# A change to a kernel

A Trainium2 kernel in raw Bass. Each change is traced through the code before it is run; then its result is given, and at the end why.

## The inputs

From the reference program:

~~~python
kernel_name = 'mk_xattn_ffn_d2_seqx_r8_65e5ba'
~~~

The reference program's inputs, by name, type and shape:

~~~text
x: float32 [128, 64, 128]
ctx_2048: float32 [128, 64, 256]
mask_BxS2_fk1: float32 [128, 64]
mask_BxS2_if0: int32 [128, 64]
L0_xattn_W_src: float32 [256, 256]
L0_xattn_b_src: float32 [256]
L0_xattn_W_tgt: float32 [128, 128]
L0_xattn_b_tgt: float32 [128]
L0_xattn_W_out: float32 [128, 256]
L0_xattn_b_out: float32 [128]
L0_ffn_router_w: float32 [128, 8]
L0_ffn_router_b: float32 [8]
L0_ffn_up_w: float32 [8, 128, 512]
L0_ffn_up_b: float32 [8, 512]
L0_ffn_down_w: float32 [8, 512, 128]
L0_ffn_down_b: float32 [8, 128]
L0_ffn_sh_up_w: float32 [128, 512]
L0_ffn_sh_up_b: float32 [512]
L0_ffn_sh_down_w: float32 [512, 128]
L0_ffn_sh_down_b: float32 [128]
L1_xattn_W_in: float32 [128, 128]
L1_xattn_b_in: float32 [128]
L1_xattn_g_res: float32 [128]
L1_xattn_g_init: float32 [256]
L1_ffn_expert_embeddings: float32 [8, 128]
L1_ffn_first_linear: float32 [8, 256, 128]
L1_ffn_second_linear: float32 [8, 128, 256]
~~~

## The kernel

This version passes the check below. Parts that the changes do not touch are left out, as marked.

~~~python
from contextlib import ExitStack
import numpy as np
import concourse.bass as bass
from concourse import mybir
F32 = mybir.dt.float32
BF16 = mybir.dt.bfloat16
I32 = mybir.dt.int32
U32 = mybir.dt.uint32
ALU = mybir.AluOpType
ACT = mybir.ActivationFunctionType
AX = mybir.AxisListType
P = 128
BATCH, SEQ, H, CTX = 128, 64, 128, 256
TOKENS = BATCH * SEQ
TILES = TOKENS // P
HEADS, HEAD_DIM = 8, 16
PAIRS = HEADS // 2
E0, F0 = 8, 512
# ... lines 19 to 21 left out
BLOCK = 256
BLOCKS = 2 * TOKENS // BLOCK + E0
SLOTS = BLOCKS * BLOCK
WIDE = 512
RING = 4
SCALE = HEAD_DIM ** -0.5
# ... lines 28 to 32 left out
C_ID, C_DECAY, C_BEFORE, C_ONES, C_PART, C_ROW, C_HALF, C_IND, C_IOTA, C_KEEP = 0, 128, 256, 384, 512, 513, 514, 516, 644, 772
C_COLS = C_KEEP + TILES * E0
W_UP, W_DOWN, W_UPB, W_DNB = 0, F0, 2 * F0, 2 * F0 + CHUNKS0
W_COLS = W_DNB + H
def constants():
# ... lines 38 to 47 left out
    for j in range(2):
        c[:, C_HALF + j] = (i // HEAD_DIM) % 2 == j
# ... lines 50 to 52 left out
    c[:, C_KEEP:] = (np.arange(TILES * E0) % TILES != 0)
    return c
def at_least(eng, sem, n):
    if isinstance(n, int) and n <= 0:
        return
    eng.wait_ge(sem, n)
def wait_alone(eng, sem, n, met, at):
    if isinstance(n, int) and n <= 0:
        return
    if not isinstance(n, int):
        n = eng.to_reg(n)
    eng.wait_ge(met, at)
    eng.wait_ge(sem, n)
def slot_wait(t, u, each):
    return each * (t // RING + 1) if isinstance(t, int) else (t - u) * (each // RING) + each
def tile_of(a, t):
    if isinstance(t, int):
        return a[:, t, :]
    return a[:, bass.ds(t, 1), :].rearrange("p a c -> p (a c)")
# ... lines 72 to 83 left out
def least(n, most):
    return min(n, most) if isinstance(n, int) else n
def exists(t):
    return not isinstance(t, int) or 0 <= t < TILES
# ... lines 88 to 96 left out
def attention_phase(nc, io, keep):
    X, XN, XNT, LOG, C = keep["X"], keep["XN"], keep["XNT"], keep["LOG"], keep["C"]
    with ExitStack() as ctx:
# ... lines 100 to 112 left out
        wo = sb("a_wo", [P, 2 * P])
        rw = sb("a_rw", [P, E0])
        cols = sb("a_cols", [P, 3])
        rows = sb("a_rows", [P, P + E0])
        ind = sb("a_ind", [2, P], BF16)
        eps = sb("a_eps", [P, 2])
        stat = sb("a_stat", [P, RING, 6])
        stat2 = sb("a_stat2", [P, RING, 6])
        mv = sb("a_mv", [P, RING, 2, 2])
        ve = sb("a_ve", [P, RING, 2])
        rstd = sb("a_rstd", [P, RING, 2])
        xn = sb("a_xn", [P, RING, P])
        xn2 = sb("a_xn2", [P, RING, P])
        xT = sb("a_xT", [P, RING, 2, P])
        qT = sb("a_qT", [P, 2, P])
        kT = sb("a_kT", [P, 2, 2 * P])
        V = sb("a_V", [P, 2, 2, PAIRS, 2, HEAD_DIM + 1])
        top = sb("a_top", [P, 2, HEADS])
        D = sb("a_D", [P, 2, PAIRS, 2, SEQ])
        PR = sb("a_P", [P, 2, PAIRS, 2 * SEQ])
        PT = sb("a_PT", [P, 2, PAIRS, P])
        rin = sb("a_rin", [P, 2, HEADS])
        upd = sb("a_upd", [P, 2, P])
        updT = sb("a_updT", [P, 2, P])
# ... lines 137 to 147 stand in the diff
        setup = sem("a_setup")
        x_landed = [sem(f"a_x_landed{u}") for u in range(RING)]
        c_landed = [sem(f"a_c_landed{u}") for u in range(RING)]
        names = ("stat mv ve rstd xn xTp xT qkv masks halves q k v scores top shifted probs PTp PT pv rin upd updTp "
                 "updT proj xb x1 stat2 mv2 xn2 x2 lgp lg kept keptT").split()
        s = {n: sem("a_" + n) for n in names}
        n_consts = 12
        block = ctx.enter_context(nc.Block())
        @block.sync
        def _(sp):
            for dst, src in ((C, io["consts"]), (wq, io["wqT"]), (wk, io["wkT"]), (wv, io["wvT"]), (wo, io["woT"]),
                             (rw, io["L0_ffn_router_w"])):
                sp.dma_start(dst[:], src).then_inc(consts_landed, 16)
            for j, name in enumerate(("L0_xattn_b_tgt", "b_k", "b_v")):
                sp.dma_start(cols[:, j:j + 1], io[name].rearrange("(p o) -> p o", o=1)).then_inc(consts_landed, 16)
            off = 0
            for name in ("L0_xattn_b_out", "L0_ffn_router_b"):
                n = io[name].shape[0]
                sp.dma_start(rows[:, off:off + n], io[name].partition_broadcast(P)).then_inc(consts_landed, 16)
# ... lines 167 to 169 left out
            def step(t, u):
# ... lines 171 to 173 left out
                at_least(sp, s["qkv"], t - RING + 1)
# ... lines 175 to 177 left out
                sp.dma_start(tile_of(X, t), row_of(io["x_tiles"], t)).then_inc(x_landed[u], 16)
# ... lines 179 to 184 left out
        def _(pool):
            nc.gpsimd.memset(zero[:], 0.0).then_inc(zeros_out, 16)
            nc.gpsimd.memset(V[:], 0.0).then_inc(setup, 1)
            nc.gpsimd.memset(eps[:], -0.5).then_inc(setup, 1)
            nc.gpsimd.memset(half[:], 0.0).then_inc(setup, 1)
            pool.wait_ge(setup, 3)
            for b in range(2):
                for ring in range(2):
                    for j in range(2):
                        nc.gpsimd.memset(V[j * SEQ:(j + 1) * SEQ, ring, b, :, j, HEAD_DIM], 1.0).then_inc(setup, 1)
            for j in range(2):
                nc.gpsimd.memset(half[j * SEQ:(j + 1) * SEQ, j:j + 1], 1.0).then_inc(setup, 1)
            pool.wait_ge(consts_landed, 16 * (n_consts + 1))
            nc.gpsimd.tensor_copy(ind[:], C[0:2, C_IND:C_IND + P]).then_inc(setup, 1)
            pool.wait_ge(setup, 13)
            for j in range(2):
                nc.gpsimd.tensor_scalar(mvj[:, :, j], maskT[:], half[:, j:j + 1], None, ALU.mult).then_inc(setup, 1)
            pool.wait_ge(setup, 15)
            def hold(name, n):
                wait_alone(pool, s[name], n, setup, 15)
            def step(k, v):
                t, u = k, v
                if exists(t):
                    wait_alone(pool, c_landed[u], slot_wait(t, u, 48), setup, 15)
                    hold("scores", t - RING + 1)
                    nc.gpsimd.tensor_scalar(mneg[:, u, :], mpair[:, u, :], 0.0, NEG, ALU.is_equal,
# ... lines 211 to 216 stand in the diff
                    hold("mv2", least(k - 2, TILES))
                    nc.gpsimd.tensor_scalar(ve[:, v, lo:hi], mv[:, v, lo:hi, 1], LN_EPS, None,
                                            ALU.add).then_inc(s["ve"], 1)
# ... lines 220 to 232 stand in the diff
            hold("ve", 1)
            nc.gpsimd.tensor_tensor(rstd[:, RING - 1, 0:1], ve[:, RING - 1, 0:1], eps[:, 0:1],
                                    ALU.pow).then_inc(s["rstd"], 1)
            staggered(pool, step, TILES, 2 * RING, RING, peel=RING)
        @block.vector
        def _(dve):
            def stats(t, u, which, at, st, name, after):
                nc.vector.bn_stats(st[:, u, :], tile_of(X, t)).then_inc(s[name], 1)
                wait_alone(dve, s[name], t + 1, setup, 15)
                nc.vector.bn_aggr(mv[:, at, which, :], st[:, u, :]).then_inc(s[after], 1)
            def first_stats(t, u):
                if exists(t):
                    wait_alone(dve, x_landed[u], slot_wait(t, u, 16), setup, 15)
                    stats(t, u, 0, (u - 1) % RING, stat, "stat", "mv")
            dve.wait_ge(setup, 15)
            dve.wait_ge(consts_landed, 16 * (n_consts + 1))
            first_stats(0, 0)
            def step(k, v):
                w = (v - 1) % RING
                if exists(k) or exists(k - 4):
                    dve.wait_ge(s["rstd"], k + 1)
                    at_least(dve, s["xTp"], k - RING + 1)
                if exists(k):
                    nc.vector.tensor_scalar(xn[:, v, :], tile_of(X, k), mv[:, w, 0, 0:1], rstd[:, w, 0:1],
                                            ALU.subtract, ALU.mult).then_inc(s["xn"], 1)
                t, u = k - 4, v
                if exists(t):
                    at_least(dve, s["kept"], t - RING + 1)
# ... lines 261 to 273 stand in the diff
                    Sv = S[:, :, 0:2 * SEQ].rearrange("p g (j s) -> p g j s", j=2)
                    nc.vector.tensor_reduce(top[:, w, :].rearrange("p (g j) -> p g j", j=2), Sv, AX.X,
                                            ALU.max).then_inc(s["top"], 1)
                    dve.wait_ge(s["top"], t + 1)
                    at_least(dve, s["probs"], t - 1)
# ... lines 279 to 284 stand in the diff
                    dve.wait_ge(s["halves"], t + 1)
                    nc.vector.scalar_tensor_tensor(qT[:, w, :], qkv[:, 0, :], cols[:, 0:1], mrow[:, u, :],
                                                   ALU.add, ALU.mult).then_inc(s["q"], 1)
                    nc.vector.scalar_tensor_tensor(kT[:, w, :].rearrange("p (j c) -> p j c", j=2),
                                                   qkv[:, 1, :].unsqueeze(1).broadcast_to([P, 2, P]),
                                                   cols[:, 1:2], mhalf[:, u, :].rearrange("p (j c) -> p j c", j=2),
                                                   ALU.add, ALU.mult).then_inc(s["k"], 1)
                    at_least(dve, s["pv"], t - 1)
                    for b in range(2):
                        nc.vector.tensor_tensor(
                            V[:, w, b, :, :, 0:HEAD_DIM],
                            qkv[:, 2 + b, :].rearrange("p (g j d) -> p g j d", g=PAIRS, j=2),
# ... lines 297 to 317 stand in the diff
            ident = C[:, C_ID:C_ID + P]
            pe.wait_ge(consts_landed, 16 * (n_consts + 1))
            pe.wait_ge(setup, 15)
            def step(k, v):
                t, u = k, v
                if exists(t):
                    pe.wait_ge(s["xn"], t + 1)
                at_least(pe, s["updT"], least(k - 2, TILES))
                if exists(k - 4):
                    pe.wait_ge(s["xn2"], k - 3)
                    mm = nc.tensor.transpose(turned[:, 1, :], xn2[:, u, :], ident)
                if exists(t):
                    mm = nc.tensor.transpose(turned[:, 0, :], xn[:, u, :], ident)
# ... lines 331 to 337 stand in the diff
                    at_least(pe, s["v"], 2 * t)
                    for c in range(2):
                        nc.tensor.matmul(qkv[:, 1, :], wk[:, c * P:(c + 1) * P], ctxT[:, u, c, :, 0:SEQ],
                                         start=c == 0, stop=c == 1)
                    for b in range(2):
                        for c in range(2):
                            nc.tensor.matmul(qkv[:, 2 + b, :], ctxT[:, u, c, b, :], wv[:, c * P:(c + 1) * P], start=c == 0, stop=c == 1)
                    pe.wait_ge(s["xT"], t + 1)
                    nc.tensor.matmul(qkv[:, 0, :], wq[:], xT[:, u, 0, :], start=True, stop=True).then_inc(s["qkv"], 1)
                t, w = k - 1, (v - 1) % 2
                if exists(t):
                    pe.wait_ge(s["probs"], t + 1)
                    at_least(pe, s["PT"], t)
# ... lines 351 to 362 stand in the diff
                    for g in range(PAIRS):
                        r = slice(32 * g, 32 * g + 32)
                        for b in range(2):
                            keys = kT[r, w, :].rearrange("p (j b s) -> p j b s", j=2, b=2)[:, :, b, :]
                            mm = nc.tensor.matmul(S[b * SEQ:(b + 1) * SEQ, g, 0:2 * SEQ],
# ... lines 368 to 378 stand in the diff
                    pe.wait_ge(s["v"], 2 * t + 2)
                    for b in range(2):
# ... lines 381 to 400 stand in the diff
            act.wait_ge(zeros_out, 16)
            for dst in io["zeroed"]:
                act.dma_start(dst, zero[:]).then_inc(zeros_out, 16)
            act.wait_ge(consts_landed, 16 * (n_consts + 1))
            def step(k, v):
                lo, hi = 0 if exists(k) else 1, 2 if exists(k - 4) else 1
                if lo < hi:
                    act.wait_ge(s["xTp"], k + 1)
                    at_least(act, s["keptT"], least(k - 7, TILES))
# ... lines 410 to 415 stand in the diff
                    for j in range(2):
# ... lines 417 to 429 stand in the diff
                t, w = k - 2, (v - 2) % 2
                if exists(t):
                    act.wait_ge(s["updTp"], t + 1)
                    at_least(act, s["proj"], t - 1)
                    nc.scalar.activation(updT[:, w, :], turned[:, 2, :], ACT.Identity,
                                         bias=cols[:, 2:3]).then_inc(s["updT"], 1)
            staggered(act, step, TILES, 2 * RING, RING)
            act.wait_ge(zeros_out, 16 + 16 * len(io["zeroed"]))
def route(nc, dve, link, LOG, C, w, rank_ps, total_ps, pe_needs, pe_done, act_needs, act_done, second):
    TE = [P, TILES, E0]
    def over_e(a):
        return a.unsqueeze(2).broadcast_to(TE)
    iota = C[:, C_IOTA:C_IOTA + E0].unsqueeze(1).broadcast_to(TE)
    rest = LOG
    for n in range(2):
        top, hot = w["top"][:, n, :], w["hot"][:, n]
        link(nc.vector.tensor_reduce(top, rest[:], AX.X, ALU.max))
        link(nc.vector.tensor_tensor(w["a"][:], rest[:], over_e(top), ALU.is_equal))
        link(nc.vector.scalar_tensor_tensor(w["b"][:], w["a"][:], -float(E0), iota, ALU.mult, ALU.add))
        link(nc.vector.tensor_reduce(w["t"][:], w["b"][:], AX.X, ALU.min))
        link(nc.vector.tensor_tensor(hot, w["b"][:], over_e(w["t"][:]), ALU.is_equal))
        if n == 0:
            link(nc.vector.scalar_tensor_tensor(w["rest"][:], hot, NEG, LOG[:], ALU.mult, ALU.add))
# ... lines 453 to 455 left out
    else:
        link(nc.vector.tensor_tensor(w["a"][:], LOG[:], over_e(w["top"][:, 0, :]), ALU.subtract))
        link(nc.vector.tensor_tensor(w["t"][:], w["top"][:, 1, :], w["top"][:, 0, :], ALU.subtract), act_needs)
    dve.wait_ge(act_done, 1)
    if second:
        link(nc.vector.tensor_scalar(w["sum"][:], w["exp2"][:], 1.0, None, ALU.add))
        link(nc.vector.reciprocal(w["w"][:, 0, :], w["sum"][:]))
        link(nc.vector.tensor_tensor(w["w"][:, 1, :], w["exp2"][:], w["w"][:, 0, :], ALU.mult))
        link(nc.vector.tensor_scalar(w["t"][:], w["w"][:, 1, :], 0.0, None, ALU.is_gt))
        link(nc.vector.tensor_tensor(w["a"][:], w["hot"][:, 1], over_e(w["t"][:]), ALU.mult))
        link(nc.vector.tensor_tensor(w["chosen"][:], w["a"][:], w["hot"][:, 0], ALU.add), pe_needs)
    else:
        link(nc.vector.tensor_reduce(w["sum"][:], w["b"][:], AX.X, ALU.add))
        link(nc.vector.reciprocal(w["w"][:, 0, :], w["sum"][:]))
        link(nc.vector.tensor_tensor(w["w"][:, 1, :], w["exp2"][:], w["w"][:, 0, :], ALU.mult))
        link(nc.vector.tensor_tensor(w["chosen"][:], w["hot"][:, 0], w["hot"][:, 1], ALU.add), pe_needs)
    dve.wait_ge(pe_done, 1)
    link(nc.vector.tensor_tensor_scan(w["upto"][:], C[:, C_KEEP:C_KEEP + TILES * E0], total_ps[:], 0.0,
                                      ALU.mult, ALU.add))
    link(nc.vector.tensor_tensor(w["rank"][:], w["upto"][:], total_ps[:], ALU.subtract))
    link(nc.vector.tensor_tensor(w["rank"][:], w["rank"][:], rank_ps[:], ALU.add))
    rank = w["rank"][:].rearrange("p (e t) -> p e t", e=E0)
    if second:
        link(nc.vector.tensor_scalar(w["upto"][:], w["rank"][:], float(CAPACITY), float(OUT_OF_RANGE),
                                     ALU.is_ge, ALU.mult))
        link(nc.vector.tensor_tensor(w["rank"][:], w["rank"][:], w["upto"][:], ALU.add))
        link(nc.vector.tensor_scalar(w["base"][:], C[:, C_IOTA:C_IOTA + E0], float(CAPACITY), None, ALU.mult))
    else:
        count = w["upto"][:].rearrange("p (e t) -> p e t", e=E0)[:, :, TILES - 1]
        full = TOKENS // BLOCK
        link(nc.vector.tensor_scalar(w["steps"][:], C[:, C_IOTA:C_IOTA + full], float(BLOCK), None, ALU.mult))
        link(nc.vector.tensor_tensor(w["over"][:], count.unsqueeze(2).broadcast_to([P, E0, full]),
                                     w["steps"][:].unsqueeze(1).broadcast_to([P, E0, full]), ALU.is_gt))
        link(nc.vector.tensor_reduce(w["blocks"][:], w["over"][:], AX.X, ALU.add))
        link(nc.vector.tensor_tensor_scan(w["last"][:], C[:, C_ONES:C_ONES + E0], w["blocks"][:], 0.0,
                                          ALU.mult, ALU.add))
        link(nc.vector.tensor_tensor(w["first"][:], w["last"][:], w["blocks"][:], ALU.subtract))
        link(nc.vector.tensor_scalar(w["base"][:], w["first"][:], float(BLOCK), None, ALU.mult))
        one = [1, BLOCKS, E0]
        link(nc.vector.tensor_tensor(w["owns"][:], w["first"][0:1, :].unsqueeze(1).broadcast_to(one),
                                     C[0:1, C_IOTA:C_IOTA + BLOCKS].unsqueeze(2).broadcast_to(one), ALU.is_le))
        link(nc.vector.tensor_reduce(w["owner_f"][:], w["owns"][:], AX.X, ALU.add))
        link(nc.vector.tensor_scalar(w["owner"][:], w["owner_f"][:], -1.0, None, ALU.add))
    link(nc.vector.tensor_tensor(rank, rank, w["base"][:].unsqueeze(2).broadcast_to([P, E0, TILES]), ALU.add))
    for n in range(2):
        link(nc.vector.tensor_tensor(w["a"][:], w["hot"][:, n], rank.rearrange("p e t -> p t e"), ALU.mult))
        slot = w["slot_f"][:, n, :]
        link(nc.vector.tensor_reduce(slot, w["a"][:], AX.X, ALU.add))
        if second:
            weight = w["w"][:, n, :]
            link(nc.vector.tensor_scalar(w["t"][:], weight, 0.0, float(OUT_OF_RANGE), ALU.is_le, ALU.mult))
            link(nc.vector.tensor_tensor(slot, slot, w["t"][:], ALU.add))
            link(nc.vector.tensor_scalar(w["t"][:], slot, float(TOKENS), None, ALU.is_lt))
            link(nc.vector.tensor_tensor(weight, weight, w["t"][:], ALU.mult))
    return nc.vector.tensor_copy(w["slot"][:].rearrange("p t n -> p n t"), w["slot_f"][:])
def route_buffers(m, keep, tag):
    sb = m.sb
    w = {n: sb(tag + n, [P, TILES, E0]) for n in ("a", "b", "rest")}
    w.update({n: sb(tag + n, [P, E0 * TILES]) for n in ("upto", "rank")})
    w.update({n: sb(tag + n, [P, TILES]) for n in ("t", "sum", "exp2")})
    w.update({n: sb(tag + n, [P, E0]) for n in ("blocks", "last", "first", "base")})
    w.update(hot=sb(tag + "hot", [P, 2, TILES, E0]), chosen=sb(tag + "chosen", [P, TILES, E0], BF16),
             top=sb(tag + "top", [P, 2, TILES]), slot_f=sb(tag + "slot_f", [P, 2, TILES]),
             steps=sb(tag + "steps", [P, TOKENS // BLOCK]), over=sb(tag + "over", [P, E0, TOKENS // BLOCK]),
             owns=sb(tag + "owns", [1, BLOCKS, E0]), owner_f=sb(tag + "owner_f", [1, BLOCKS]),
             owner=keep["OWNER"], w=keep["W"], slot=keep["SLOT"],
             before=sb(tag + "before", [P, P], BF16), ones=sb(tag + "ones", [P, P], BF16))
    return w
def route_exps(nc, act, w, needs, done, second):
    act.wait_ge(needs, 1)
    if not second:
        nc.scalar.activation(w["b"][:], w["a"][:], ACT.Exp)
    nc.scalar.activation(w["exp2"][:], w["t"][:], ACT.Exp).then_inc(done, 1)
# ... lines 529 to 532 left out
    nc.tensor.matmul(rank_ps[:], w["before"][:], chosen, start=True, stop=True)
    nc.tensor.matmul(total_ps[:], w["ones"][:], chosen, start=True, stop=True).then_inc(done, 1)
GROUP = 4
# ... lines 536 to 538 left out
def copy_group(nc, dve, keep, rows, index, g, v, copied, sent):
    if not isinstance(g, int) or g >= 2:
        dve.wait_ge(sent[v], group_wait(g - 2, v, 32 * GROUP) if isinstance(g, int) else (g - v) * 16 * GROUP)
    nc.vector.tensor_copy(rows[:, v], tile_of(keep["XN"][:].rearrange("p (g t) c -> p g (t c)", t=GROUP), g)
                          ).then_inc(copied, 1)
    nc.vector.tensor_copy(index[:, v], tile_of(keep["SLOT"][:].rearrange("p (g t) n -> p g (t n)", t=GROUP), g)
                          ).then_inc(copied, 1)
def scatter_rows(nc, pool, rows, index, copied, sent, dst, most):
    def step(g, v):
        wait_alone(pool, copied, 2 * g + 2, copied, 2)
        for t in range(GROUP):
            for n in range(2):
                slot = index[:, v, 2 * t + n:2 * t + n + 1]
                nc.gpsimd.indirect_dma_start(dst, bass.IndirectOffsetOnAxis(ap=slot, axis=0),
                                             rows[:, v, t * P:(t + 1) * P], None, bounds_check=most - 1,
# ... lines 554 to 559 left out
def shared_phase(nc, io, keep):
    X, XNT, C = keep["X"], keep["XNT"], keep["C"]
    SUB = WIDE // P
    assert WIDE == GROUP * P
    with ExitStack() as ctx:
# ... lines 565 to 567 left out
        rows, index = sb("b_rows", [P, 2, GROUP * P]), sb("b_index", [P, 2, 2 * GROUP], U32)
# ... lines 569 to 571 left out
        G = sb("b_G", [P, 2, CHUNKS0, WIDE])
# ... lines 573 to 583 left out
        def _(sp):
            sp.dma_start(WS[:], io["shared_w"]).then_inc(s["landed"], 16)
            for e in range(E0):
                sp.dma_start(keep["WE"][:, e, :], io["expert_w"][e]).then_inc(s["experts_landed"], 16)
            sp.wait_ge(s["experts_landed"], 16 * E0)
# ... lines 589 to 593 left out
        def _(pool):
            nc.gpsimd.tensor_copy(w["before"][:], C[:, C_BEFORE:C_BEFORE + P]).then_inc(s["tables"], 1)
            nc.gpsimd.tensor_copy(w["ones"][:], C[:, C_ONES:C_ONES + P]).then_inc(s["tables"], 1)
            scatter_rows(nc, pool, rows, index, s["copied"], sent, io["xg0"], SLOTS)
# ... lines 598 to 614 left out
        def _(pe):
            pe.wait_ge(s["landed"], 32)
            xt = XNT[:].rearrange("p (g t) c -> p g (t c)", g=GROUPS)
            def step(k, v):
                if not isinstance(k, int) or k < GROUPS:
                    for c in range(CHUNKS0):
                        at_least(pe, s["gelu"], CHUNKS0 * (k - 1) + c + 1)
                        nc.tensor.matmul(hid[:, c, :], up[:, c * P:(c + 1) * P], tile_of(xt, k), start=True,
# ... lines 623 to 640 left out
        def _(dve):
# ... lines 642 to 648 left out
            route(nc, dve, link, keep["LOG"], C, w, rank_ps, total_ps, s["counts_wanted"], s["counts"],
                  s["exps_wanted"], s["exps"], second=False).then_inc(s["slots"], 1)
            dve.wait_ge(s["slots"], 1)
            for g in range(2):
                copy_group(nc, dve, keep, rows, index, g, g, s["copied"], sent)
            xv = X[:].rearrange("p (g t) c -> p g (t c)", g=GROUPS)
            dve.wait_ge(s["landed"], 32)
            def step(k, v, more):
                bias = WS[:, W_DNB:W_DNB + H].unsqueeze(1).broadcast_to([P, SUB, H])
                x4 = tile_of(xv, k)
                nc.vector.tensor_tensor(x4.rearrange("p (t c) -> p t c", t=SUB), x4.rearrange("p (t c) -> p t c", t=SUB),
                                        bias, ALU.add).then_inc(s["biased"], 1)
                dve.wait_ge(s["biased"], k + 1)
                dve.wait_ge(s["y"], k + 1)
                nc.vector.tensor_tensor(x4, x4, y[:, v, :], ALU.add).then_inc(s["added"], 1)
                if more:
                    copy_group(nc, dve, keep, rows, index, k + 2, v, s["copied"], sent)
# ... lines 666 to 673 left out
            link(nc.vector.tensor_tensor_scan(ends[:], ones, lens[:], 0.0, ALU.mult, ALU.add))
            link(nc.vector.tensor_scalar(ends[:], ends[:], -1.0, None, ALU.add))
            link(nc.vector.tensor_scalar(neg[:], ends[:], 0.0, float(SEQ), ALU.is_lt, ALU.mult))
            link(nc.vector.tensor_tensor(ends[:], ends[:], neg[:], ALU.add))
            box = [P, SEQ, PATCHES]
            link(nc.vector.tensor_tensor(hits[:], ends[:].unsqueeze(1).broadcast_to(box),
                                         C[:, C_IOTA:C_IOTA + SEQ].unsqueeze(2).broadcast_to(box), ALU.is_equal))
            link(nc.vector.tensor_reduce(mark[:], hits[:], AX.X, ALU.max))
            link(nc.vector.tensor_tensor_scan(plug[:], ones, mark[:], 0.0, ALU.mult, ALU.add))
            link(nc.vector.tensor_scalar(plug[:], plug[:], -1.0, 0.0, ALU.add, ALU.max))
            nc.vector.tensor_scalar(plug[:], plug[:], float(PATCHES - 1), C[:, C_ROW:C_ROW + 1], ALU.min,
                                    ALU.add).then_inc(s["plugged"], 1)
def experts_phase(nc, io, keep):
    C, OWNER = keep["C"], keep["OWNER"]
    SUB = BLOCK // P
    with ExitStack() as ctx:
# ... lines 690 to 692 left out
        W = sb("e_w", [P, RING, W_COLS])
        rows = sb("e_rows", [P, RING, SUB, P])
        xT = sb("e_xT", [P, 2, BLOCK])
        G = sb("e_G", [P, 2, CHUNKS0, BLOCK])
        Y = sb("e_Y", [P, RING, SUB, P])
# ... lines 698 to 700 left out
        s = {n: sem("e_" + n) for n in "w xTp xT hid gelu yp y".split()}
# ... lines 702 to 711 left out
        def _(sp):
            def step(k, v):
                if real(k):
                    at_least(sp, s["xTp"], k - RING + 1)
                    sp.dma_start(rows[:, v], blk(src, k)).then_inc(landed[v], 16)
# ... lines 717 to 724 left out
        def _(pe):
            ident = C[:, C_ID:C_ID + P]
            def step(k, v):
                if real(k):
                    pe.wait_ge(landed[v], 16 * (k // RING + 1) if isinstance(k, int) else (k - v) * 4 + 16)
                    at_least(pe, s["xT"], k - 1)
                    for n in range(SUB):
                        mm = nc.tensor.transpose(xTp[:, v % 2, n * P:(n + 1) * P], rows[:, v, n, :], ident)
                    mm.then_inc(s["xTp"], 1)
                k, v = k - 1, (v - 1) % RING
                if real(k):
                    pe.wait_ge(s["w"], k + 1)
                    pe.wait_ge(s["xT"], k + 1)
                    at_least(pe, s["gelu"], 2 * k - 2)
                    for c in range(CHUNKS0):
                        mm = nc.tensor.matmul(hid[:, v % 2, c, :], W[:, v, W_UP + c * P:W_UP + (c + 1) * P], xT[:, v % 2, :],
# ... lines 741 to 769 left out
        def _(dve):
            def step(k, v):
                if real(k):
                    dve.wait_ge(s["xTp"], k + 1)
                    at_least(dve, s["hid"], 2 * k - 2)
                    nc.vector.tensor_copy(xT[:, v % 2, :], xTp[:, v % 2, 0:BLOCK]).then_inc(s["xT"], 1)
                    at_least(dve, s["y"], k - RING + 1)
                    e = dve.value_load(OWNER[0:1, bass.ds(k, 1)], min_val=0, max_val=E0 - 1)
                    nc.vector.tensor_copy(W[:, v, :], tile_of(WE, e)).then_inc(s["w"], 1)
                k, v = k - 2, (v - 2) % RING
                if real(k):
# ... lines 781 to 783 left out
                    nc.vector.tensor_tensor(Y[:, v], yp[:, v % 2, 0:BLOCK].rearrange("p (n c) -> p n c", n=SUB),
                                            W[:, v, W_DNB:W_DNB + H].unsqueeze(1).broadcast_to([P, SUB, H]),
                                            ALU.add).then_inc(s["y"], 1)
# ... lines 787 to 795 left out
def depool_phase(nc, io, keep):
    X, XN, LOG, C = keep["X"], keep["XN"], keep["LOG"], keep["C"]
    with ExitStack() as ctx:
# ... lines 799 to 806 left out
        rw = sb("d_rw", [P, E1])
# ... lines 808 to 813 left out
        stat2, mv2, ve2, rstd2 = sb("d_stat2", [P, RING, 6]), sb("d_mv2", [P, RING, 2]), sb(
            "d_ve2", [P, RING, 1]), sb("d_rstd2", [P, RING, 1])
        z, xn = sb("d_z", [P, RING, P]), sb("d_xn", [P, RING, P])
        xT = sb("d_xT", [P, RING, 2, P])
        turned, Gp, Hp, lgp = (ps("d_" + n, [P, 512]) for n in ("turned", "Gp", "Hp", "lgp"))
        s = {n: sem("d_" + n) for n in (
            "weights setup copied ss ms rc hot cg y1 x2 stat mv ve R3 z xTp xT Gp GT H h x3 stat2 mv2 ve2 rstd2 xn "
            "kept lgp lg").split()}
# ... lines 822 to 824 left out
        met = (s["setup"], 2)
        block = ctx.enter_context(nc.Block())
        @block.sync
        def _(sp):
            sp.dma_start(win[:], io["winT"]).then_inc(s["weights"], 16)
            sp.dma_start(rw[:], io["embT"]).then_inc(s["weights"], 16)
# ... lines 831 to 844 left out
        def _(pool):
            nc.gpsimd.memset(power_of[:], -0.5).then_inc(s["setup"], 1)
            pool.wait_ge(s["weights"], n_w)
            nc.gpsimd.tensor_scalar(winG[:], win[:], g_res[:], None, ALU.mult).then_inc(s["setup"], 1)
            pool.wait_ge(*met)
            def power(t, u, needs, between, done, src, mid, out, scale, shift):
                wait_alone(pool, s[needs], t + 1, *met)
                nc.gpsimd.tensor_scalar(mid[:, u, :], src, scale, shift, ALU.mult, ALU.add).then_inc(s[between], 1)
                wait_alone(pool, s[between], t + 1, *met)
                nc.gpsimd.tensor_tensor(out[:, u, :], mid[:, u, :], power_of[:], ALU.pow).then_inc(s[done], 1)
            def step(k, v):
                t, u = k, v
                if exists(t):
                    wait_alone(pool, s["x2"], t - RING + 1, *met)
# ... lines 859 to 861 left out
                if exists(t):
                    power(t, u, "mv2", "ve2", "rstd2", mv2[:, u, 1:2], ve2, rstd2, 1.0, LN_EPS)
# ... lines 864 to 867 left out
                if exists(t):
                    wait_alone(pool, s["xn"], t + 1, *met)
                    nc.gpsimd.tensor_copy(tile_of(XN, t), xn[:, u, :]).then_inc(s["kept"], 1)
            staggered(pool, step, TILES, RING, RING)
        @block.vector
        def _(dve):
            dve.wait_ge(s["weights"], n_w)
            dve.wait_ge(*met)
            W = keep["W"]
            def stats(t, u, st, mv_, name, after):
                nc.vector.bn_stats(st[:, u, :], tile_of(X, t)).then_inc(s[name], 1)
                wait_alone(dve, s[name], t + 1, *met)
                nc.vector.bn_aggr(mv_[:, u, :], st[:, u, :]).then_inc(s[after], 1)
            def step(k, v):
                t, u = k - 3, (v - 3) % RING
                if exists(t):
                    dve.wait_ge(s["H"], t + 1)
                    nc.vector.tensor_tensor(tile_of(X, t), tile_of(X, t), Hp[:, 0:P], ALU.add).then_inc(s["h"], 1)
                    dve.wait_ge(s["h"], t + 1)
                    nc.vector.tensor_tensor(tile_of(X, t), tile_of(X, t), b_in[:], ALU.add).then_inc(s["x3"], 1)
                    wait_alone(dve, s["x3"], t + 1, *met)
                    stats(t, u, stat2, mv2, "stat2", "mv2")
                t, u = k - 1, (v - 1) % RING
                if exists(t):
                    dve.wait_ge(got[u], slot_wait(t, u, 32))
                    for n, name in ((0, "y1"), (1, "x2")):
                        nc.vector.scalar_tensor_tensor(tile_of(X, t), Y[:, u, n, :], W[:, n, bass.ds(t, 1)],
                                                       tile_of(X, t), ALU.mult, ALU.add).then_inc(s[name], 1)
                        wait_alone(dve, s[name], t + 1, *met)
                    stats(t, u, stat, mv, "stat", "mv")
                t, u = k, v
                if exists(t):
# ... lines 900 to 904 left out
                    nc.vector.tensor_tensor(cg[:, u, :], cr[:, u, 0:H], g_init[:], ALU.mult).then_inc(s["cg"], 1)
                t, u = k - 1, (v - 1) % RING
                if exists(t):
                    dve.wait_ge(s["R3"], t + 1)
                    nc.vector.tensor_scalar(z[:, u, :], tile_of(X, t), mv[:, u, 0:1], R3[:, u, :],
                                            ALU.subtract, ALU.mult).then_inc(s["z"], 1)
                t, u = k - 3, (v - 3) % RING
                if exists(t):
                    dve.wait_ge(s["rstd2"], t + 1)
                    at_least(dve, s["kept"], t - RING + 1)
                    nc.vector.tensor_scalar(xn[:, u, :], tile_of(X, t), mv2[:, u, 0:1], rstd2[:, u, :],
                                            ALU.subtract, ALU.mult).then_inc(s["xn"], 1)
                t = k - 5
                if exists(t):
                    dve.wait_ge(s["lgp"], t + 1)
                    nc.vector.tensor_copy(tile_of(LOG, t), lgp[:, 0:E1]).then_inc(s["lg"], 1)
            staggered(dve, step, TILES, 2 * RING, RING)
        @block.tensor
        def _(pe):
            ident, decay = C[:, C_ID:C_ID + P], C[:, C_DECAY:C_DECAY + P]
            pe.wait_ge(s["weights"], n_w)
            pe.wait_ge(*met)
            def step(k, v):
                t = k - 2
                mm = None
                at_least(pe, s["xT"], min(k - 2, TILES + 2) if isinstance(k, int) else k - 2)
                if exists(k - 4):
                    pe.wait_ge(s["xn"], k - 3)
                    mm = nc.tensor.transpose(turned[:, P:2 * P], xn[:, v, :], ident)
                if exists(t):
                    pe.wait_ge(s["z"], t + 1)
                    mm = nc.tensor.transpose(turned[:, 0:P], z[:, (v - 2) % RING, :], ident)
# ... lines 937 to 939 left out
                if exists(t):
# ... lines 941 to 943 left out
                    pe.wait_ge(s["xT"], k - 1)
                    at_least(pe, s["h"], t)
                    nc.tensor.matmul(Hp[:, 0:P], xT[:, v, 0, :], winG[:], start=True, stop=False)
# ... lines 947 to 950 left out
                if exists(t):
                    pe.wait_ge(s["xT"], k - 1)
                    at_least(pe, s["lg"], t)
                    nc.tensor.matmul(lgp[:, 0:E1], xT[:, v, 1, :], rw[:], start=True, stop=True).then_inc(s["lgp"], 1)
            staggered(pe, step, TILES, 2 * RING, RING)
        @block.scalar
        def _(act):
            def step(k, v):
# ... lines 959 to 965 left out
                if lo < hi:
                    act.wait_ge(s["xTp"], k - 1)
                    at_least(act, s["H"], least(k - 5, TILES))
                    at_least(act, s["lgp"], least(k - 7, TILES))
                    nc.scalar.copy(xT[:, v, lo:hi, :].rearrange("p a c -> p (a c)"),
                                   turned[:, lo * P:hi * P]).then_inc(s["xT"], 1)
                t, u = k - 2, (v - 2) % RING
                if exists(t):
# ... lines 974 to 976 left out
                    nc.scalar.activation(GT[:, u, :], Gp[:, 0:P], ACT.Copy, scale=rc[:, u, :]).then_inc(s["GT"], 1)
            staggered(act, step, TILES, 2 * RING, RING)
def second_route_phase(nc, io, keep):
    C = keep["C"]
    with ExitStack() as ctx:
        m = Mem(nc, ctx)
        w = route_buffers(m, keep, "r_")
        rows, index = m.sb("r_rows", [P, 2, GROUP * P]), m.sb("r_index", [P, 2, 2 * GROUP], U32)
# ... lines 985 to 989 left out
        def _(pool):
            nc.gpsimd.tensor_copy(w["before"][:], C[:, C_BEFORE:C_BEFORE + P]).then_inc(s["tables"], 1)
            nc.gpsimd.tensor_copy(w["ones"][:], C[:, C_ONES:C_ONES + P]).then_inc(s["tables"], 1)
            scatter_rows(nc, pool, rows, index, s["copied"], sent, io["xg1"], TOKENS)
# ... lines 994 to 1000 left out
        def _(dve):
# ... lines 1002 to 1008 left out
            route(nc, dve, link, keep["LOG"], C, w, rank_ps, total_ps, s["counts_wanted"], s["counts"],
                  s["exps_wanted"], s["exps"], second=True).then_inc(s["slots"], 1)
            dve.wait_ge(s["slots"], 1)
            for g in range(2):
                copy_group(nc, dve, keep, rows, index, g, g, s["copied"], sent)
            with dve.Fori(1, GROUPS // 2) as i:
                for v in range(2):
                    copy_group(nc, dve, keep, rows, index, 2 * i + v, v, s["copied"], sent)
def second_experts_phase(nc, io, keep):
    C = keep["C"]
    SUB, STEPS, PER = WIDE // P, TOKENS // WIDE, CAPACITY // WIDE
    with ExitStack() as ctx:
# ... lines 1021 to 1023 left out
        W = sb("f_w", [P, 2, 2 * F1])
        rows, Y = sb("f_rows", [P, RING, SUB, P]), sb("f_Y", [P, RING, SUB, P])
        xT, G = sb("f_xT", [P, 2, WIDE]), sb("f_G", [P, 2, CHUNKS1, WIDE])
        xTp, hid, yp = ps("f_xTp", [P, 2, WIDE]), ps("f_hid", [P, 2, CHUNKS1, WIDE]), ps("f_yp", [P, 2, WIDE])
        s = {n: sem("f_" + n) for n in "weights w xTp xT hid relu yp y".split()}
# ... lines 1029 to 1038 left out
        def _(sp):
            for e in range(E1):
                sp.dma_start(WE[:, e, :], io["expert1_w"][e]).then_inc(s["weights"], 16)
            def step(k, v):
                if real(k):
                    at_least(sp, s["xTp"], k - RING + 1)
                    sp.dma_start(rows[:, v], blk(src, k)).then_inc(landed[v], 16)
# ... lines 1046 to 1053 left out
        def _(pool):
            pool.wait_ge(s["weights"], 16 * E1)
            def step(e, v):
                wait_alone(pool, s["yp"], PER * (e - 1), s["weights"], 16 * E1)
                nc.gpsimd.tensor_copy(W[:, v, :], tile_of(WE, e)).then_inc(s["w"], 1)
# ... lines 1059 to 1064 left out
        def _(pe):
            ident = C[:, C_ID:C_ID + P]
            def step(k, v):
                if real(k):
                    pe.wait_ge(landed[v], slot_wait(k, v, 16))
                    at_least(pe, s["xT"], k - 1)
                    for n in range(SUB):
                        mm = nc.tensor.transpose(xTp[:, v % 2, n * P:(n + 1) * P], rows[:, v, n, :], ident)
                    mm.then_inc(s["xTp"], 1)
                k, v = k - 1, (v - 1) % RING
                if real(k):
                    pe.wait_ge(s["w"], k // PER + 1)
                    pe.wait_ge(s["xT"], k + 1)
                    at_least(pe, s["relu"], k - 1)
                    for c in range(CHUNKS1):
                        mm = nc.tensor.matmul(hid[:, v % 2, c, :], W[:, v // PER, c * P:(c + 1) * P], xT[:, v % 2, :],
# ... lines 1081 to 1102 left out
        def _(dve):
            def step(k, v):
                if real(k):
                    dve.wait_ge(s["xTp"], k + 1)
                    at_least(dve, s["hid"], k - 1)
                    nc.vector.tensor_copy(xT[:, v % 2, :], xTp[:, v % 2, :]).then_inc(s["xT"], 1)
# ... lines 1109 to 1116 left out
def output_phase(nc, io, keep):
    X, W = keep["X"], keep["W"]
    with ExitStack() as ctx:
        m = Mem(nc, ctx)
        index, Y = m.sb("o_index", [P, 2, RING], U32), m.sb("o_Y", [P, RING, 2, P])
        copied, added, setup = m.sem("o_copied"), m.sem("o_added"), m.sem("o_setup")
# ... lines 1123 to 1126 left out
        def _(pool):
            nc.gpsimd.memset(Y[:], 0.0).then_inc(setup, 1)
            pool.wait_ge(setup, 1)
            def step(t, u):
                wait_alone(pool, added, 2 * (t - RING + 1), setup, 1)
                gather_rows(nc, pool, keep, t, u, index, copied, got, Y, io["yg1"], TOKENS, (setup, 1))
            staggered(pool, lambda t, u: step(t, u) if exists(t) else None, TILES, RING, RING)
        @block.vector
        def _(dve):
            dve.wait_ge(setup, 1)
            def step(t, u):
                dve.wait_ge(got[u], slot_wait(t, u, 32))
                for n in range(2):
                    nc.vector.scalar_tensor_tensor(tile_of(X, t), Y[:, u, n, :], W[:, n, bass.ds(t, 1)],
                                                   tile_of(X, t), ALU.mult, ALU.add).then_inc(added, 1)
                    if n == 0:
                        wait_alone(dve, added, 2 * t + 1, setup, 1)
            staggered(dve, lambda t, u: step(t, u) if exists(t) else None, TILES, RING, RING)
        @block.sync
        def _(sp):
            def step(t, u):
                sp.wait_ge(added, 2 * t + 2)
                sp.dma_start(row_of(io["out_tiles"], t), tile_of(X, t)).then_inc(out_done, 16)
            staggered(sp, lambda t, u: step(t, u) if exists(t) else None, TILES, RING, RING)
            sp.wait_ge(out_done, 16 * TILES)
def build(nc, io, out):
# ... lines 1153 to 1170 left out
    with ExitStack() as ctx:
        m = Mem(nc, ctx)
        keep = {
            "X": m.sb("X", [P, TILES, H]), "XN": m.sb("XN", [P, TILES, H]),
            "LOG": m.sb("LOG", [P, TILES, E0]), "C": m.sb("C", [P, C_COLS]),
# ... lines 1176 to 1181 left out
                keep["XNT"] = Mem(nc, inner).sb("XNT", [P, TILES, P])
# ... lines 1183 to 1233 left out
~~~

## The check

Each version is built for the chip and then run in the instruction-level simulator with its race detector on. The run must end, and the outputs must be finite and agree with the reference within bounds. A version can fail by a data race, a semaphore race, a deadlock, NaN or inf, wrong values, a read of memory that it has not written, or a refusal by the build. The simulator fills memory that was never written with NaN and refuses most reads of bytes that still belong to an earlier tile.

## Change 1, to the kernel above

~~~diff
--- before.py
+++ after.py
@@ -137,11 +137,11 @@
         zero = sb("a_zero", [P, 2048])
         turned = ps("a_turned", [P, 4, P])
         qkv = ps("a_qkv", [P, 4, P])
-        proj = qkv[:, 0, :]
         S = ps("a_S", [P, PAIRS, 512])
         PTp = ps("a_PTp", [P, PAIRS, P])
         O = ps("a_O", [P, 512])
         U = O[:, 0:HEADS * (HEAD_DIM + 1)].rearrange("p (h c) -> p h c", h=HEADS)
+        proj = O[:, 256:256 + P]
         lgp = O[:, 400:400 + E0]
         consts_landed = sem("a_consts_landed")
         zeros_out = sem("a_zeros_out")
@@ -211,6 +211,13 @@
                                             ALU.mult).then_inc(s["masks"], 1)
                     hold("xn", t + 1)
                     nc.gpsimd.tensor_tensor(tile_of(X, t), tile_of(X, t), rows[:, 0:P], ALU.add).then_inc(s["xb"], 1)
+                t, u = k - 5, (v - 5) % RING
+                if exists(t):
+                    hold("xn2", t + 1)
+                    nc.gpsimd.tensor_tensor(tile_of(X, t), tile_of(X, t), xn2[:, u, :], ALU.add).then_inc(s["x2"], 1)
+                    nc.gpsimd.tensor_copy(tile_of(XN, t), xn2[:, u, :]).then_inc(s["kept"], 1)
+                    hold("xT", k)
+                    nc.gpsimd.tensor_copy(tile_of(XNT, t), xT[:, u, 1, :]).then_inc(s["keptT"], 1)
                 lo, hi = 0 if exists(k + 1) else 1, 2 if exists(k - 3) else 1
                 if lo < hi:
                     hold("mv", least(k + 2, TILES))
@@ -220,13 +227,6 @@
                     hold("ve", k + 2)
                     nc.gpsimd.tensor_tensor(rstd[:, v, lo:hi], ve[:, v, lo:hi], eps[:, lo:hi],
                                             ALU.pow).then_inc(s["rstd"], 1)
-                t, u = k - 5, (v - 5) % RING
-                if exists(t):
-                    hold("xn2", t + 1)
-                    nc.gpsimd.tensor_tensor(tile_of(X, t), tile_of(X, t), xn2[:, u, :], ALU.add).then_inc(s["x2"], 1)
-                    nc.gpsimd.tensor_copy(tile_of(XN, t), xn2[:, u, :]).then_inc(s["kept"], 1)
-                    hold("xT", k)
-                    nc.gpsimd.tensor_copy(tile_of(XNT, t), xT[:, u, 1, :]).then_inc(s["keptT"], 1)
             hold("mv", 1)
             nc.gpsimd.tensor_scalar(ve[:, RING - 1, 0:1], mv[:, RING - 1, 0, 1:2], LN_EPS, None,
                                     ALU.add).then_inc(s["ve"], 1)
@@ -261,13 +261,6 @@
                     at_least(dve, s["x2"], t - RING + 1)
                     nc.vector.tensor_scalar(xn2[:, u, :], tile_of(X, t), mv[:, w, 1, 0:1], rstd[:, w, 1:2],
                                             ALU.subtract, ALU.mult).then_inc(s["xn2"], 1)
-                t, u = k - 3, (v - 3) % RING
-                if exists(t):
-                    dve.wait_ge(s["xb"], t + 1)
-                    dve.wait_ge(s["proj"], t + 1)
-                    nc.vector.tensor_tensor(tile_of(X, t), tile_of(X, t), proj, ALU.add).then_inc(s["x1"], 1)
-                    wait_alone(dve, s["x1"], t + 1, setup, 15)
-                    stats(t, u, 1, v, stat2, "stat2", "mv2")
                 t, u, w = k - 1, (v - 1) % RING, (v - 1) % 2
                 if exists(t):
                     dve.wait_ge(s["scores"], t + 1)
@@ -279,6 +272,28 @@
                     nc.vector.tensor_tensor(D[:, w], Sv, top[:, w, :].rearrange("p (g j) -> p g j", j=2)
                                             .unsqueeze(3).broadcast_to([P, PAIRS, 2, SEQ]),
                                             ALU.subtract).then_inc(s["shifted"], 1)
+                t, u, w = k - 2, (v - 2) % RING, (v - 2) % 2
+                if exists(t):
+                    dve.wait_ge(s["pv"], t + 1)
+                    nc.vector.reciprocal(rin[:, w, :], U[:, :, HEAD_DIM]).then_inc(s["rin"], 1)
+                    dve.wait_ge(s["rin"], t + 1)
+                    at_least(dve, s["updTp"], t - 1)
+                    nc.vector.tensor_tensor(upd[:, w, :].rearrange("p (h d) -> p h d", h=HEADS), U[:, :, 0:HEAD_DIM],
+                                            rin[:, w, :].unsqueeze(2).broadcast_to([P, HEADS, HEAD_DIM]),
+                                            ALU.mult).then_inc(s["upd"], 1)
+                t, u = k - 3, (v - 3) % RING
+                if exists(t):
+                    dve.wait_ge(s["xb"], t + 1)
+                    dve.wait_ge(s["proj"], t + 1)
+                    nc.vector.tensor_tensor(tile_of(X, t), tile_of(X, t), proj, ALU.add).then_inc(s["x1"], 1)
+                    wait_alone(dve, s["x1"], t + 1, setup, 15)
+                    stats(t, u, 1, v, stat2, "stat2", "mv2")
+                t = k - 5
+                if exists(t):
+                    dve.wait_ge(s["lgp"], t + 1)
+                    nc.vector.tensor_tensor(tile_of(LOG, t), lgp, rows[:, P:P + E0],
+                                            ALU.add).then_inc(s["lg"], 1)
+                first_stats(k + 1, (v + 1) % RING)
                 t, u, w = k, v, v % 2
                 if exists(t):
                     dve.wait_ge(s["qkv"], t + 1)
@@ -297,21 +312,6 @@
                             mvj[:, bass.ds(2 * t + b, 1), :].unsqueeze(3).broadcast_to([P, 1, 2, HEAD_DIM])
                             .broadcast_to([P, PAIRS, 2, HEAD_DIM]),
                             ALU.mult).then_inc(s["v"], 1)
-                t, u, w = k - 2, (v - 2) % RING, (v - 2) % 2
-                if exists(t):
-                    dve.wait_ge(s["pv"], t + 1)
-                    nc.vector.reciprocal(rin[:, w, :], U[:, :, HEAD_DIM]).then_inc(s["rin"], 1)
-                    dve.wait_ge(s["rin"], t + 1)
-                    at_least(dve, s["updTp"], t - 1)
-                    nc.vector.tensor_tensor(upd[:, w, :].rearrange("p (h d) -> p h d", h=HEADS), U[:, :, 0:HEAD_DIM],
-                                            rin[:, w, :].unsqueeze(2).broadcast_to([P, HEADS, HEAD_DIM]),
-                                            ALU.mult).then_inc(s["upd"], 1)
-                t = k - 5
-                if exists(t):
-                    dve.wait_ge(s["lgp"], t + 1)
-                    nc.vector.tensor_tensor(tile_of(LOG, t), lgp, rows[:, P:P + E0],
-                                            ALU.add).then_inc(s["lg"], 1)
-                first_stats(k + 1, (v + 1) % RING)
             staggered(dve, step, TILES, 2 * RING, RING, peel=RING)
         @block.tensor
         def _(pe):
@@ -331,7 +331,6 @@
                 if exists(k - 4) or exists(t):
                     mm.then_inc(s["xTp"], 1)
                 if exists(t):
-                    at_least(pe, s["x1"], least(t - 2, TILES))
                     pe.wait_ge(c_landed[u], 48 * (t // RING + 1) if isinstance(t, int) else (t - u) * 12 + 48)
                     at_least(pe, s["q"], t)
                     at_least(pe, s["k"], t)
@@ -351,12 +350,24 @@
                     for g in range(PAIRS):
                         mm = nc.tensor.transpose(PTp[:, g, :], PR[:, w, g, :], ident)
                     mm.then_inc(s["PTp"], 1)
+                if exists(k) or exists(k - 4):
+                    pe.wait_ge(s["xT"], k + 1)
+                at_least(pe, s["upd"], least(k - 1, TILES))
+                at_least(pe, s["x1"], least(k - 2, TILES))
+                at_least(pe, s["lg"], least(k - 4, TILES))
+                t, u, w = k - 2, (v - 2) % RING, (v - 2) % 2
+                if exists(t):
+                    nc.tensor.transpose(turned[:, 2, :], upd[:, w, :], ident).then_inc(s["updTp"], 1)
+                    nc.tensor.matmul(proj, xT[:, u, 0, :], wo[:, 0:P], start=True, stop=False)
+                if exists(k - 4):
+                    nc.tensor.matmul(lgp, xT[:, v, 1, :], rw[:], start=True, stop=True,
+                                     skip_group_check=True).then_inc(s["lgp"], 1)
                 t, u, w = k, v, v % 2
                 if exists(t):
+                    pe.wait_ge(s["q"], t + 1)
+                    pe.wait_ge(s["k"], t + 1)
                     pe.wait_ge(s["masks"], t + 1)
                     at_least(pe, s["shifted"], t)
-                    pe.wait_ge(s["q"], t + 1)
-                    pe.wait_ge(s["k"], t + 1)
                     for g in range(PAIRS):
                         nc.tensor.matmul(S[:, g, 0:2 * SEQ], ind[:], mneg[:, u, :].unsqueeze(1)
                                          .broadcast_to([2, 2, SEQ]), start=True, stop=True)
@@ -368,11 +379,6 @@
                                                   qT[r, w, b * SEQ:(b + 1) * SEQ], keys, start=False, stop=True,
                                                   skip_group_check=True)
                     mm.then_inc(s["scores"], 1)
-                at_least(pe, s["upd"], least(k - 1, TILES))
-                at_least(pe, s["lg"], least(k - 4, TILES))
-                if exists(k - 4):
-                    pe.wait_ge(s["xT"], k + 1)
-                    nc.tensor.matmul(lgp, xT[:, v, 1, :], rw[:], start=True, stop=True).then_inc(s["lgp"], 1)
                 t, w = k - 1, (v - 1) % 2
                 if exists(t):
                     pe.wait_ge(s["PT"], t + 1)
@@ -381,20 +387,13 @@
                         for g in range(PAIRS):
                             mm = nc.tensor.matmul(O[b * SEQ:(b + 1) * SEQ, g * 34:(g + 1) * 34],
                                                   PT[:, w, g, b * SEQ:(b + 1) * SEQ],
-                                                  V[:, w, b, g, :, :], start=True, stop=True)
+                                                  V[:, w, b, g, :, :], start=True, stop=True, skip_group_check=True)
                     mm.then_inc(s["pv"], 1)
-                t, u, w = k - 2, (v - 2) % RING, (v - 2) % 2
-                if exists(t):
-                    pe.wait_ge(s["upd"], t + 1)
-                    nc.tensor.transpose(turned[:, 2, :], upd[:, w, :], ident).then_inc(s["updTp"], 1)
-                    at_least(pe, s["v"], least(2 * k + 2, 2 * TILES))
-                    at_least(pe, s["q"], least(k + 1, TILES))
-                    at_least(pe, s["k"], least(k + 1, TILES))
-                    at_least(pe, s["x1"], t)
-                    nc.tensor.matmul(proj, xT[:, u, 0, :], wo[:, 0:P], start=True, stop=False)
+                t, w = k - 2, (v - 2) % 2
+                if exists(t):
                     pe.wait_ge(s["updT"], t + 1)
-                    nc.tensor.matmul(proj, updT[:, w, :], wo[:, P:2 * P], start=False,
-                                     stop=True).then_inc(s["proj"], 1)
+                    nc.tensor.matmul(proj, updT[:, w, :], wo[:, P:2 * P], start=False, stop=True,
+                                     skip_group_check=True).then_inc(s["proj"], 1)
             staggered(pe, step, TILES, 2 * RING, RING)
         @block.scalar
         def _(act):
@@ -410,6 +409,13 @@
                     at_least(act, s["lgp"], least(k - 7, TILES))
                     at_least(act, s["proj"], least(k - 3, TILES))
                     nc.scalar.copy(xT[:, v, lo:hi, :], turned[:, lo:hi, :]).then_inc(s["xT"], 1)
+                t, w = k - 1, (v - 1) % 2
+                if exists(t):
+                    act.wait_ge(s["shifted"], t + 1)
+                    at_least(act, s["PTp"], t - 1)
+                    nc.scalar.activation(PR[:, w].rearrange("p g c -> p (g c)"),
+                                         D[:, w].rearrange("p g j c -> p (g j c)"), ACT.Exp,
+                                         scale=SCALE).then_inc(s["probs"], 1)
                 if exists(k):
                     act.wait_ge(c_landed[v], slot_wait(k, v, 48))
                     at_least(act, s["k"], k - RING + 1)
@@ -417,13 +423,7 @@
                         a = nc.scalar.activation(mhalf[:, v, j * P:(j + 1) * P], mrow[:, v, :], ACT.Copy,
                                                  scale=C[:, C_HALF + j:C_HALF + j + 1])
                     a.then_inc(s["halves"], 1)
-                t, w = k - 1, (v - 1) % 2
-                if exists(t):
-                    act.wait_ge(s["shifted"], t + 1)
-                    at_least(act, s["PTp"], t - 1)
-                    nc.scalar.activation(PR[:, w].rearrange("p g c -> p (g c)"),
-                                         D[:, w].rearrange("p g j c -> p (g j c)"), ACT.Exp,
-                                         scale=SCALE).then_inc(s["probs"], 1)
+                if exists(t):
                     act.wait_ge(s["PTp"], t + 1)
                     at_least(act, s["pv"], t - 1)
                     nc.scalar.copy(PT[:, w], PTp[:]).then_inc(s["PT"], 1)
~~~

### Trace

1. The hunks, in order.
 - `proj` moves from `qkv[:, 0, :]` to `O[:, 256:384]`.
 - Pool: the x2/kept/keptT block moves ahead of ve/rstd.
 - DVE: the order becomes scores, upd (k-2), x1 (k-3), lg (k-5), `first_stats`, then q/k/v.
 - PE: the `x1` wait leaves the qkv block. `updTp`, the first `proj` matmul and `lgp` now precede scores. Only the second `proj` matmul stays last. Several matmuls gain `skip_group_check=True`.
 - ACT: Exp moves ahead of the halves.

2. Does the new `proj` fit in its bank? `O` is `[P, 512]` in fp32, 2048 bytes, exactly one bank. `U` covers columns 0..135, `proj` 256..383 and `lgp` 400..407. PV writes `O[..., g * 34:(g + 1) * 34]`, so g=3 ends at 136. Columns are disjoint and in bounds, and no space is added.

3. Can the moved PE waits form a cycle? At PE step k the new block needs xT >= k+1, upd >= k-1, x1 >= k-2 and lg >= k-4.
 - For k=0 it needs xT >= 1. ACT copies xT after `xTp` 1, which PE has issued, so that closes.
 - For k=2 it needs upd >= 1. DVE step 2 first takes scores >= 2 from PE step 1, then pv >= 1. PE step 1 issues PV for tile 0, so that closes.
 - For k=3 it needs x1 >= 1. DVE step 3 reaches x1 after scores 3 and pv 2, both from PE step 2. proj 1 also comes from PE step 2.
 - For k=5 it needs lg >= 1, from DVE step 5. That step needs lgp >= 1, which PE issued at k=4.
 
 DVE's q for tile k now follows these reads, and PE waits for q only afterwards. No cycle appears in the printed waits.

4. Do the Pool and ACT moves introduce a cycle? At step k Pool handles tile k-5 before rstd k+2. It needs xn2 >= k-4, produced by DVE step k-1, and that step needs rstd >= k from Pool step k-2. It also needs `xT` >= k, from ACT step k-1, which depends on PE xTp k. That transpose needs xn k, from DVE step k-1. All are earlier results. ACT's Exp needs `shifted` k, from DVE step k, which precedes q of tile k. PE's PT transposes need that Exp. The halves follow Exp on ACT, and DVE waits for halves only after issuing `shifted`. This closes.

5. The removed `x1` wait guarded the qkv bank while `proj` lived there. With `proj` in `O`, DVE reads of the qkv bank are the q, k and v instructions, and the retained waits on `q`, `k` and `v` still precede the writes. In `O`, the replacement is `at_least(pe, s["x1"], least(k - 2, TILES))`, ahead of the first proj write. Tile k-3 has then been read, so this overwrite is guarded.

6. Does the accumulation of `proj` survive between its halves? The PE queue for k=2, tile 0, reads:
 - `nc.tensor.matmul(proj, xT[:, u, 0, :], wo[:, 0:P], start=True, stop=False)`, bank O, all 128 partitions.
 - Scores, in the S banks.
 - PV for tile 1: `O[b * SEQ:(b + 1) * SEQ, g * 34:(g + 1) * 34]` with `start=True`, b=0 on partitions 0..63 and b=1 on 64..127.
 - `nc.tensor.matmul(proj, updT[:, w, :], wo[:, P:2 * P], start=False, stop=True, ...)`.
 
 The Trainium skill's PSUM page says a first-flag matmul clears the written-bits of the whole 2 KiB bank on the quadrants it writes, and that a later matmul without the flag overwrites where the bit is clear. PV for b=0 clears quadrants 0 and 1, and for b=1 quadrants 2 and 3. The bits of columns 256..383 are therefore clear when the second proj matmul arrives, and PV sets only its own columns. The second matmul replaces the xT product.

7. A middle trip, k=20: proj tile 18 starts, `lgp` for tile 16 follows with `start=True` on 128 partitions, then PV for tile 19 with `start=True`, then the second proj matmul for tile 18. The bits are cleared twice. The last proj trip is k=65, tile 63: PV of tile 64 does not exist, but `exists(61)` holds, so `lgp` still clears the bank between the halves. At k=64 the same `lgp` clears it for tile 62. Every one of the 64 tiles loses `xT @ wo[:, 0:P]`.

8. Does `skip_group_check=True` protect the partial? The flag by name concerns a check over groups and does not alter `start` on the PV or `lgp` matmuls. It leaves the cleared bits as they are. In the old order both halves of proj were adjacent on PE, with only waits between them, so no first-flag matmul intervened.

9. Are the reads of bank O apart from PE writes? DVE's `lg` for tile k-4 runs in DVE step k+1, after waits on pv >= k and proj >= k-1 while those tiles exist. The `U` read for tile k-1 waits only for pv >= k, while PE may still issue the second proj matmul for tile k-2 behind PV. The bytes are disjoint, yet the bank and quadrants are the same, and the skill's PSUM page counts that as a collision if simultaneous. At k=2, DVE step 3 reads `U` for tile 1 after pv 2, and PE's second proj for tile 0 needs only updT 1. No wait orders this pair. DVE must first run a reduce and a subtract of 1024 elements each after scores, while PE needs only the small PV matmuls and one proj matmul. Actual overlap is thus unlikely, though a detector that orders accesses per bank could name it.

10. Does the lost product change the result visibly? `x1` becomes X plus bias plus only the updT half of the projection. X then feeds stats, the router logits and both expert phases. The lost term is finite and of the size of a normalised row times a weight matrix. No NaN arises, because the columns are overwritten with finite sums.

11. Weighing: the cleared written-bits are certain on every schedule and every tile, and on a chip give finite wrong values. The unordered `U` read beside the second proj write in bank O is the rival, met first if the detector judges whole banks by ordering alone. The forecast is wrong values, with the bank conflict as the main alternative.

Verdict before the run: it gives wrong values (chance of passing: 3 in 100).

### Result

The version failed with a data race.

~~~text
PsumBankConflict: PSUM bank conflict (core 0): DVE READ(a_O) and the earlier PE WRITE(a_O) both use PSUM bank 7, partitions 0-31, and nothing orders them: the earlier instruction is PE instruction #87 and engine DVE is only synchronized with PE instructions through #86.
Prior Instruction I-1643 :  PE Matmult wait:S[a_updT]>=1 out=[dt.float32@a_O_set+256:[[512, 128], [1, 128]]] in=[dt.float32@a_wo_set+128:[[256, 128], [1, 128]], dt.float32@a_updT_set:[[256, 128], [1, 128]]] start_tensor_calc=False stop_tensor_calc=True tile_size=(128, 128) tile_position=(0, 0)  update:S[a_proj]++1
Current Instruction I-771 : DVE Reciprocal wait:S[a_pv]>=2 out=[dt.float32@a_rin_set+8:[[16, 128], [1, 8]]] in=[dt.float32@a_O_set+16:[[512, 128], [17, 8]]]  update:S[a_rin]++1
~~~

## Trying a fix

Step 9 found this pair: I-771 is the `Reciprocal` of tile 1 after `a_pv` 2, and PE #87, I-1643, is tile 0's second `proj` matmul; DVE knows only #86. Ordering alone leaves steps 6 and 7: PV and `lgp` clear the partial's bits, so both must leave the pair.

~~~diff
--- before.py
+++ after.py
@@ -359,8 +359,9 @@
                 if exists(t):
                     nc.tensor.transpose(turned[:, 2, :], upd[:, w, :], ident).then_inc(s["updTp"], 1)
-                    nc.tensor.matmul(proj, xT[:, u, 0, :], wo[:, 0:P], start=True, stop=False)
                 if exists(k - 4):
                     nc.tensor.matmul(lgp, xT[:, v, 1, :], rw[:], start=True, stop=True,
                                      skip_group_check=True).then_inc(s["lgp"], 1)
+                if exists(t):
+                    nc.tensor.matmul(proj, xT[:, u, 0, :], wo[:, 0:P], start=True, stop=False)
                 t, u, w = k, v, v % 2
                 if exists(t):
@@ -380,4 +381,9 @@
                                                   skip_group_check=True)
                     mm.then_inc(s["scores"], 1)
+                t, w = k - 2, (v - 2) % 2
+                if exists(t):
+                    pe.wait_ge(s["updT"], t + 1)
+                    nc.tensor.matmul(proj, updT[:, w, :], wo[:, P:2 * P], start=False,
+                                     stop=True).then_inc(s["proj"], 1)
                 t, w = k - 1, (v - 1) % 2
                 if exists(t):
@@ -390,9 +396,4 @@
                                                   V[:, w, b, g, :, :], start=True, stop=True, skip_group_check=True)
                     mm.then_inc(s["pv"], 1)
-                t, w = k - 2, (v - 2) % 2
-                if exists(t):
-                    pe.wait_ge(s["updT"], t + 1)
-                    nc.tensor.matmul(proj, updT[:, w, :], wo[:, P:2 * P], start=False, stop=True,
-                                     skip_group_check=True).then_inc(s["proj"], 1)
             staggered(pe, step, TILES, 2 * RING, RING)
         @block.scalar
~~~

PE step k now runs `lgp`, first `proj`, scores, second `proj`, PV. Only S banks are written between the halves, and `pv` k covers every write to O in that step. The next step waits for `upd`, `x1` and `lg` before writing O again. The new `updT` wait precedes PV, but ACT needs only `PTp` and `updTp` already issued and older `pv`, so no cycle appears. A slip in the left-out lines or another hidden race remains possible. Chance of passing: 86 in 100.

The patched version passed the check.

The run confirms a race-free order in the simulator and outputs within bounds; the version was not run on a chip. It cures both faults and keeps the early first half. PE now issues PV only after the wait for `updT`. Two forecast claims need correcting: after k=64 no PV exists, step 65 is covered by `proj` 64, and the lone `lgp` matmul of steps 66 and 67 by the `lgp` count; ACT also needs more than the three named, such as `at_least(act, s["proj"], t - 1)`.

## Why change 1 failed

The Trainium skill's PSUM page sets the deciding rule: two engines are kept apart by bank and 32-partition quadrant, whatever the columns. Before the change `proj = qkv[:, 0, :]` kept this write out of bank O, so `pv` was enough for the `U` read. On a chip, overlapping accesses raise `PSUM_COLLISION` and can return wrong reads; whether they would overlap in time was not run.

The trace in hindsight. Step 9 found the exact pair and wrote "No wait orders this pair", then called overlap "unlikely" on durations. Step 11 ranked the written-bits fault first, as certain in its values. The check runs with its race detector on, and a missing order is enough for it; the pair already exists in PE step 2 and DVE step 3, long before outputs are compared.

The timing argument also used a wrong count: `D[:, w]` and `Sv` hold 4 × 2 × 64 = 512 elements per partition, not 1024. It also left the wait for `updT` out of what PE needs there: ACT copies `updT` for tile 0 after `PT` for tile 1, so PE may still be waiting for it when `a_pv` reaches 2, and the matmul can then come beside the read.

Steps 6 to 8 hold, though no run showed wrong values from the cleared bits, since the race stopped the run first.

To carry over. When an accumulator moves into a bank that another engine reads, check that every matmul into that bank and the reader's quadrants is ordered against each read, whatever the columns: for example, the reader waits for a count raised by that matmul or a later one, or PE waits for the read before it issues the matmul. Rank a missing order above wrong values when a race detector runs.
